# A change to a kernel

A Trainium2 kernel in raw Bass. Each change is traced through the code before it is run; then its result is given, and at the end why.

## The inputs

The reference program's inputs, by name, type and shape:

~~~text
x: float32 [1250, 768]
src: int32 [20000]
dst: int32 [20000]
edge_weight1: float32 [20000, 1]
L0_gnn_W_ah: float32 [768, 768]
L0_gnn_b_ah: float32 [768]
L0_gnn_W0: float32 [768, 768]
L0_gnn_a_src0: float32 [4, 192]
L0_gnn_a_dst0: float32 [4, 192]
L0_gnn_b0: float32 [768]
L0_gnn_W1: float32 [768, 768]
L0_gnn_a_src1: float32 [4, 192]
L0_gnn_a_dst1: float32 [4, 192]
L0_gnn_b1: float32 [768]
L0_gnn_W2: float32 [768, 768]
L0_gnn_a_src2: float32 [4, 192]
L0_gnn_a_dst2: float32 [4, 192]
L0_gnn_b2: float32 [768]
L0_gnn_W_out: float32 [2304, 768]
L0_gnn_b_out: float32 [768]
L0_mix_Wq: float32 [768, 768]
L0_mix_Wk: float32 [768, 768]
L0_mix_Wv: float32 [768, 768]
L0_mix_Wo: float32 [768, 768]
L0_mix_proj: float32 [256, 64]
L0_ffn_q_w: float32 [768, 768]
L0_ffn_q_b: float32 [768]
L0_ffn_k_w: float32 [768, 768]
L0_ffn_k_b: float32 [768]
L0_ffn_ao_w: float32 [768, 768]
L0_ffn_ao_b: float32 [768]
L0_ffn_recipe: float32 [96, 32]
L0_ffn_ctx_pat: float32 [96, 12]
L0_ffn_basis_emb: float32 [32, 768]
L0_ffn_basis_A: float32 [32, 768, 64]
L0_ffn_vout_w: float32 [64, 768]
L0_ffn_vout_b: float32 [768]
L0_ffn_up_w: float32 [768, 384]
L0_ffn_up_b: float32 [384]
L0_ffn_down_w: float32 [384, 768]
L0_ffn_down_b: float32 [768]
L0_ffn_n1_g: float32 [768]
L0_ffn_n1_b: float32 [768]
L0_ffn_n2_g: float32 [768]
L0_ffn_n2_b: float32 [768]
~~~

## The kernel

This version passes the check below. Parts that the changes do not touch are left out, as marked.

~~~python
from contextlib import ExitStack
import concourse.bass as bass
from concourse import mybir
F32 = mybir.dt.float32
I32 = mybir.dt.int32
U32 = mybir.dt.uint32
BF16 = mybir.dt.bfloat16
F32R = mybir.dt.float32r
ALU = mybir.AluOpType
ACT = mybir.ActivationFunctionType
AX = mybir.AxisListType
N, D = 1250, 768
# ... lines 13 to 33 left out
        self.eng, self.sem, self.n, self.i, self.per, self.start = eng, sem, 0, None, 0, 0
# ... lines 35 to 54 left out
def weight_view(w):
    return w.rearrange("(k p) n -> p k n", p=128)
# ... lines 57 to 73 left out
def front(nc, g):
    with ExitStack() as ctx:
        sb = lambda n, s, d=F32: ctx.enter_context(nc.sbuf_tensor(n, s, d))
        ps = lambda n, s: ctx.enter_context(nc.psum_tensor(n, s, F32))
        sem = g.sem
# ... lines 79 to 92 left out
        before = sb("fr_before", [T, T])
# ... lines 94 to 112 left out
        with nc.Block() as block:
            @block.sync
            def _(sp):
# ... lines 116 to 118 left out
                sp.dma_start(wv[:], weight_view(g.mix_Wv)).then_inc(wv_in, 16)
# ... lines 120 to 126 left out
            def _(e):
# ... lines 128 to 138 left out
                with e.Fori(0, NT // 2) as i:
                    for par in range(2):
# ... lines 141 to 147 left out
                        e.tensor_tensor(sl[:, par], stage[:, par], sh[:, par].bitcast(F32), ALU.subtract).then_inc(sl_ok, 1)
                        e.tensor_copy(g.xnT[:, :, bass.ds(n * T, T)], stage[:, par]).then_inc(xnT_ok, 1)
            @block.vector
            def _(e):
# ... lines 152 to 166 left out
                def pair(i):
                    for par in range(2):
                        n = i * 2 + par
                        e.wait_ge(tr_ok, n)
                        e.tensor_scalar(xn[:, par], x[:, n, :], mv[:, n, 0:1], rstd[:, bass.ds(n, 1)],
                                        ALU.subtract, ALU.mult).then_inc(xn_ok, 1)
                        if isinstance(n, int) and n == 1:
                            for k in range(KT):
                                e.wait_ge(wvh_ok, k + 1)
                                e.tensor_tensor(wvl[:, k], wv[:, k], wvh[:, k].bitcast(F32), ALU.subtract).then_inc(wvl_ok, 1)
# ... lines 177 to 194 left out
                seq.step(e.scalar_tensor_tensor(out=idxf[:], in0=key[:, 0:EB], scalar=spare[:], in1=first[:],
                                                op0=ALU.subtract, op1=ALU.mult))
                seq.step(e.tensor_scalar(g.edge_cell[:], idxf[:], spare[:], None, ALU.add))
            @block.scalar
            def _(e):
# ... lines 200 to 202 left out
                def values_out(n):
                    e.wait_ge(v_ok, n + 3)
                    e.activation(g.v[:, n, :].rearrange("p (c h d) -> p c h d", c=2, h=MP)[:, :, :, 0:DH],
                                 vps[0:T, :, 0:HALF].rearrange("p c (h d) -> p c h d", h=MP), ACT.Copy).then_inc(v_out, 1)
                def pair(i):
                    for par in range(2):
# ... lines 209 to 211 left out
                        e.activation(stage[:, par].rearrange("p (c k) t -> p c (k t)", c=2),
                                     tr[:, par, :, 0:3 * T], ACT.Copy).then_inc(st_ok, 1)
                        if is_first(n):
                            e.wait_ge(wv_in, 16)
                            for k in range(KT):
                                e.activation(wvh[:, k], wv[:, k], ACT.Copy).then_inc(wvh_ok, 1)
# ... lines 218 to 265 left out
def mix(nc, g, blocks):
# ... lines 267 to 269 left out
    with ExitStack() as ctx:
        sb = lambda n, s, d=F32: ctx.enter_context(nc.sbuf_tensor("mx_" + n, s, d))
        ps = lambda n, s: ctx.enter_context(nc.psum_tensor("mx_" + n, s, F32))
        sem = lambda n: g.sem("mx_" + n)
# ... lines 274 to 295 left out
        wk_in, wq_in, wo_in, pr_in = sem("wk_in"), sem("wq_in"), sem("wo_in"), sem("pr_in")
# ... lines 297 to 313 left out
        with nc.Block() as block:
            @block.sync
            def _(sp):
# ... lines 317 to 319 left out
                for w, dram, into, used in ((wk, g.mix_Wk, wk_in, None), (wq, g.mix_Wq, wq_in, None)):
                    sp.dma_start(w[:], weight_view(dram)[:, :, 0:128]).then_inc(into, 16)
                sp.dma_start(wo[:], weight_view(g.mix_Wo)).then_inc(wo_in, 16)
                with sp.Fori(1, MP) as m:
                    sp.wait_ge(klin, m)
                    sp.dma_start(wk[:], weight_view(g.mix_Wk)[:, :, bass.ds(m * 128, 128)]).then_inc(wk_in, 16)
                    sp.wait_ge(qlin, m)
                    sp.dma_start(wq[:], weight_view(g.mix_Wq)[:, :, bass.ds(m * 128, 128)]).then_inc(wq_in, 16)
# ... lines 328 to 342 left out
            def _(e):
# ... lines 344 to 431 left out
                e.wait_ge(wo_in, 16)
# ... lines 433 to 457 left out
            def _(e):
                def linear_out(m, which):
# ... lines 460 to 462 left out
                    e.activation(lin[:], LQ[:, 0:N], ACT.Copy, scale=NORM).then_inc(lin_ok, 1)
                def pair(m, last):
                    for t in range(NT):
                        e.wait_ge(kdd, m * NT + t + 1)
                        e.activation(kf[:, t], DD[0:T, (t + 1) % 2, :], ACT.Copy).then_inc(kf_ok, 1)
# ... lines 468 to 475 left out
                    for s in range(NT + 2):
# ... lines 477 to 484 left out
                        if t >= 0:
                            e.wait_ge(qtr, m * NT + t + 1)
                            e.wait_ge(out_ok, m * NT + max(t - 1, 0))
                            e.activation(qfT[:, t % 2].rearrange("p c t -> p (c t)"), TT[:, t % 2, 0:4 * T],
                                         ACT.Copy).then_inc(qfT_ok, 1)
# ... lines 490 to 493 left out
                e.wait_ge(wo_in, 16)
                e.wait_ge(cx_ok, 2 * MP)
                for k in range(KT):
                    e.activation(woh[:, k], wo[:, k], ACT.Copy).then_inc(woh_ok, 1)
                for t in range(NT):
# ... lines 499 to 501 left out
                    e.activation(sh[:, t % 2].rearrange("p (c k) t -> p c (k t)", c=2),
                                 LQ[:, 0:1024].rearrange("p (c n) -> p c n", c=2)[:, :, 0:3 * T], ACT.Copy).then_inc(ost, 1)
            @block.vector
            def _(e):
# ... lines 506 to 511 left out
                e.tensor_tensor(fl[:], fraw[:], fh[:].bitcast(F32), ALU.subtract).then_inc(pdone, 1)
# ... lines 513 to 516 left out
                def split(dst, m, which):
# ... lines 518 to 521 left out
                    for h in range(2):
                        e.tensor_tensor(dst[head[1 - h], h], lin[head[h]], dst[head[h], h].bitcast(F32), ALU.subtract).then_inc(sp_ok, 1)
                diag_of = lambda bank: DD[0:T, bank, 0:256].rearrange("p (t h r) -> p t h r", t=2, h=2)[:, :, :, 0]
                def pair(m, last):
# ... lines 526 to 540 left out
                    e.scalar_tensor_tensor(out=kbias[:], in0=dk[:], scalar=-1.0,
                                           in1=CO[0:T, 0:2].unsqueeze(1).to_broadcast([T, NT, 2]),
                                           op0=ALU.mult, op1=ALU.subtract).then_inc(kb_ok, 1)
# ... lines 544 to 553 left out
                    for s in range(NT + 3):
                        if s < NT:
# ... lines 556 to 559 left out
                            e.scalar_tensor_tensor(out=nb[:, s % 2], in0=qm[:, s % 2], scalar=-1.0, in1=dq[:, s],
                                                   op0=ALU.mult, op1=ALU.subtract).then_inc(nb_ok, 1)
# ... lines 562 to 578 left out
                for k in range(KT):
                    e.wait_ge(woh_ok, k + 1)
                    e.tensor_tensor(wol[:, k], wo[:, k], woh[:, k].bitcast(F32), ALU.subtract).then_inc(wol_ok, 1)
                def low(t):
                    e.wait_ge(ost, t + 1)
                    e.tensor_tensor(sl[:, t % 2].rearrange("p (c k) t -> p c (k t)", c=2),
                                    LQ[:, 0:1024].rearrange("p (c n) -> p c n", c=2)[:, :, 0:3 * T],
                                    sh[:, t % 2].rearrange("p (c k) t -> p c (k t)", c=2).bitcast(F32), ALU.subtract).then_inc(olo, 1)
                low(0)
                for t in range(NT):
                    if t + 1 < NT:
                        low(t + 1)
# ... lines 591 to 595 left out
def lift(nc, g):
    with ExitStack() as ctx:
        sb = lambda n, s, d=F32: ctx.enter_context(nc.sbuf_tensor("li_" + n, s, d))
        ps = lambda n, s: ctx.enter_context(nc.psum_tensor("li_" + n, s, F32))
        sem = lambda n: g.sem("li_" + n)
# ... lines 601 to 634 left out
        hi_ok, wl_ok, started = sem("hi_ok"), sem("wl_ok"), sem("started")
# ... lines 636 to 638 left out
        with nc.Block() as block:
            @block.sync
            def _(sp):
                sp.dma_start(bah[:], g.gnn_b_ah.rearrange("(k p) -> p k", p=128), allow_slow_non_contiguous=True).then_inc(b_in, 16)
                for p in range(2):
                    sp.dma_start(wa[:, p], weight_view(g.gnn_W_ah)[:, :, p * 128:(p + 1) * 128]).then_inc(wa_in[p], 16)
                for i in range(2):
                    sp.dma_start(w[:, i], weight_view(W[i])).then_inc(w_in[i], 16)
                for i in range(GL):
# ... lines 648 to 651 left out
                    if i == 1:
                        sp.wait_ge(watt_ok, 4)
                        sp.dma_start(w[:, 0], weight_view(W[2])).then_inc(w_in[0], 16)
# ... lines 655 to 672 left out
            def _(e):
                for k in range(2, KT):
                    e.wait_ge(x1_mm, k - 1)
                    e.dma_start(wa[:, k % 2], weight_view(g.gnn_W_ah)[:, :, k * 128:(k + 1) * 128]).then_inc(wa_in[2 + k % 2], 16)
                e.wait_ge(x1_ok, KT)
                for l in range(GL):
                    with e.Fori(0, NT // 2) as i:
                        for p in range(2):
# ... lines 681 to 686 left out
                            e.tensor_tensor(xl[:, p], x1T[:, :, cols], xs[:, p].bitcast(F32), ALU.subtract).then_inc(xs_ok, 1)
            @block.tensor
            def _(e):
# ... lines 690 to 721 left out
                for l, layer in enumerate(ORDER):
                    e.wait_ge(wl_ok, l + 1)
                    low = wlow[:, l % 2]
                    with e.Fori(0, NT // 2) as i:
                        for p in range(2):
# ... lines 727 to 730 left out
                            for c in range(2):
                                for k in range(KT):
                                    for x, y in ((xs, HIGH[l]), (xs, low), (xl, HIGH[l])):
# ... lines 734 to 743 left out
            def _(e):
# ... lines 745 to 749 left out
                e.activation(rows[:], A[0:2 * GI, 0:N], ACT.Copy).then_inc(rows_ok, 1)
                e.sem_inc(h_out, 1)
                def high(l):
                    e.wait_ge(w_in[l % 2], (32, 16, 48)[l])
                    e.activation(HIGH[l][:], w[:, l % 2], ACT.Copy).then_inc(hi_ok, 1)
                high(0)
                high(1)
                for l, layer, start, end in ((0, 2, 0, 5), (1, 1, 0, 3), (1, 1, 3, 5), (2, 0, 0, 5)):
                    if start > 0:
                        high(2)
                    with e.Fori(start, end) as i:
                        for p in range(2):
# ... lines 762 to 764 left out
                            e.activation(ho[:, p].rearrange("p (c n) -> p c n", c=2),
                                         (A, B)[p][0:T, 0:1024].rearrange("p (c n) -> p c n", c=2)[:, :, 0:HALF],
                                         ACT.Copy).then_inc(h_out, 1)
# ... lines 768 to 770 left out
                    if l == 0:
                        e.wait_ge(h_mm, NT + 1)
                        e.dma_start(w[:, 0], weight_view(W[0])).then_inc(w_in[0], 16)
# ... lines 774 to 776 left out
                for b, (t0, t1) in enumerate(((0, 4), (4, 8), (8, 10))):
                    ins = e.activation(rows[:, t0 * T:t1 * T], A[0:2 * GI, b * 512:b * 512 + (t1 - t0) * T], ACT.Copy)
                ins.then_inc(uvt_ok, 1)
            @block.vector
            def _(e):
                seq = Tally(e, dve)
                def low(l):
                    e.wait_ge(hi_ok, l + 1)
                    e.tensor_tensor(wlow[:, l % 2], w[:, l % 2], HIGH[l][:].bitcast(F32), ALU.subtract).then_inc(wl_ok, 1)
# ... lines 786 to 797 left out
                for s in range(NT + 1):
# ... lines 799 to 801 left out
                    if s > 0:
                        bank = (B, A)[(s - 1) % 2]
                        e.wait_ge(mt_mm, s)
                        for b, (d0, d1) in enumerate(((0, 4), (4, 8), (8, 10))):
# ... lines 806 to 809 left out
                    if s in (5, 7):
                        low((s - 5) // 2)
# ... lines 812 to 815 left out
                for i in range(GI):
                    if i == 7:
                        low(2)
# ... lines 819 to 829 left out
                seq.mark(e.tensor_tensor(uv[:, :, 0:GI], d_term, m1[:], ALU.subtract))
                seq.settle()
                e.scalar_tensor_tensor(out=uv[:, :, GI:2 * GI], in0=d_term, scalar=0.2, in1=m1[:], op0=ALU.mult,
                                       op1=ALU.subtract).then_inc(uv_ok, 1)
def graph(nc, g):
    RING = 4
    HC = GC + 1
    STEPS = 2 * NT
    LAST = GI // 2 - 1
    def over_pairs(e, pair):
        pair(0)
        with e.Fori(1, LAST) as i:
            pair(i)
        pair(LAST)
    first = lambda i: isinstance(i, int) and i == 0
    last = lambda i: isinstance(i, int) and i == LAST
    with ExitStack() as ctx:
        sb = lambda n, s, d=F32: ctx.enter_context(nc.sbuf_tensor("gr_" + n, s, d))
        ps = lambda n, s: ctx.enter_context(nc.psum_tensor("gr_" + n, s, F32))
        sem = lambda n: g.sem("gr_" + n)
        tile = lambda t: slice(t * T, (t + 1) * T)
        cnt = sb("cnt", [T, NT, N])
        ub, vb = sb("ub", [T, 2, N]), sb("vb", [T, 2, N])
        h = sb("h", [T, 2, NT, HC])
        ring = sb("ring", [T, RING, N])
        bias = sb("bias", [T, GI * GC])
# ... lines 856 to 861 stand in the diff
        den_ok, rec_ok, sc_ok, bi_ok = sem("den_ok"), sem("rec_ok"), sem("sc_ok"), sem("bi_ok")
        uv_in = [sem("uv_in0"), sem("uv_in1")]
        h_in = [sem("h_in0"), sem("h_in1")]
        sent = [sem("sent0"), sem("sent1")]
        ones_ok, loop_ok = sem("ones_ok"), sem("loop_ok")
        a_ok, t_ok, e_ok, p_ok, mm, acc_out, node_ok, dve = (
            sem(n) for n in ("a_ok", "t_ok", "e_ok", "p_ok", "mm", "acc_out", "node_ok", "dve"))
        with nc.Block() as block:
            @block.sync
            def _(sp):
                def fetch(n, p):
                    sp.dma_start(ub[:, p], g.uv[bass.ds(n, 1), :].rearrange("a n -> (a n)").partition_broadcast(T)).then_inc(uv_in[p], 16)
                    sp.dma_start(vb[:, p], g.uv[bass.ds(n + GI, 1), :].rearrange("a n -> (a n)").partition_broadcast(T)).then_inc(uv_in[p], 16)
                    sp.dma_start(h[:, p, :, 0:GC], g.h[bass.ds(n, 1)].rearrange("a (t p) c -> p (a t) c", p=T)).then_inc(h_in[p], 16)
                fetch(0, 0)
                for q in range(NT // 2):
                    sp.dma_start(cnt[:, 2 * q:2 * q + 2], g.table[2 * q * T * N:2 * (q + 1) * T * N].rearrange(
                        "(t p n) o -> p t (n o)", p=T, n=N)).then_inc(cnt_in[q], 16)
                for i, b in enumerate((g.gnn_b0, g.gnn_b1, g.gnn_b2)):
                    sp.dma_start(bias[:, i * D:(i + 1) * D], b.partition_broadcast(T)).then_inc(b_in, 16)
                fetch(1, 1)
                with sp.Fori(0, GI // 2 - 1) as i:
# ... lines 884 to 889 stand in the diff
                nodes = g.node.rearrange("(t p) (i c) -> p t i c", p=T, c=GC)
                e.wait_ge(b_in, 48)
                with e.Fori(0, GI // 2) as i:
                    for p in range(2):
                        n = i * 2 + p
                        e.wait_ge(sc_ok, n + 1)
                        e.tensor_tensor(node[:, p], node[:, p], bias[:, bass.ds(n * GC, GC)].unsqueeze(1).to_broadcast([T, NT, GC]),
                                        ALU.add).then_inc(bi_ok, 1)
                        e.wait_ge(bi_ok, n + 1)
                        e.sem_inc(started, 1)
                        e.tensor_scalar(node[:, p], node[:, p], 0.0, None, ALU.max).then_inc(node_ok, 1)
                        e.wait_ge(node_ok, n + 1)
                        e.sem_inc(started, 1)
                        e.dma_start(nodes[:, :, bass.ds(n, 1), :].rearrange("p t i c -> p t (i c)"), node[:, p]).then_inc(sent[p], 16)
                for s in sent:
                    e.wait_ge(s, 16 * GI // 2)
            @block.scalar
            def _(e):
                def sums(i, j):
                    p, s = j // NT, j % NT
                    if s == 0:
# ... lines 911 to 913 left out
                def take(n):
# ... lines 915 to 917 left out
                    for b in range(5):
                        e.activation(raw[:, 2 * b:2 * b + 2], acc[0:T, b].rearrange("p (d c) -> p d c", d=2)[:, :, 0:HC],
                                     ACT.Copy).then_inc(acc_out, 1)
# ... lines 921 to 937 left out
            def _(e):
# ... lines 939 to 942 left out
                def scale(n, p, turns):
                    e.wait_ge(acc_out, (n + 2) * 5)
                    e.tensor_scalar(den[:], raw[:, :, GC], 1e-16, None, ALU.add).then_inc(den_ok, 1)
# ... lines 946 to 950 left out
                    for d in range(NT):
                        ins = e.tensor_scalar(node[:, p, d], raw[:, d, 0:GC], rec[:, d:d + 1], None, ALU.mult)
# ... lines 953 to 975 left out
                        for s in (2 * q, 2 * q + 1):
                            e.tensor_tensor(cnt[:, s, tile(s)], cnt[:, s, tile(s)], g.ident[0:T, 0:T], ALU.add).then_inc(loop_ok, 1)
                i_is = lambda i, v: isinstance(i, int) and i == v
                loops(0)
                bound(0, 0)
                over_pairs(e, pair)
            @block.tensor
            def _(e):
                e.sem_inc(mm, RING)
                e.sem_inc(acc_out, 5)
                e.wait_ge(ones_ok, 1)
                with e.Fori(0, GI // 2) as i:
                    for j in range(STEPS):
                        p, s = j // NT, j % NT
                        e.wait_ge(p_ok, i * STEPS + j + 1)
                        if s == 0:
                            e.wait_ge(h_in[p], i * 16 + 16)
                        for d in range(NT):
                            if s == 0 and d % 2 == 0:
                                e.wait_ge(acc_out, (i * 2 + p) * 5 + d // 2 + 1)
                            ins = e.matmul(acc[0:T, d // 2, d % 2 * 256:d % 2 * 256 + HC], ring[:, j % RING, tile(d)],
# ... lines 997 to 1016 stand in the diff
        wh_ok, wl_ok, lo_ok = sem("wh_ok"), sem("wl_ok"), sem("lo_ok")
        stats_ok, started = sem("stats_ok"), sem("started")
        in_, sent = [sem("in0"), sem("in1")], [sem("sent0"), sem("sent1")]
        tr_mm, st_ok, mm, xm_ok, pre_ok, x_ok = (sem(n) for n in ("tr_mm", "st_ok", "mm", "xm_ok", "pre_ok", "x_ok"))
        with nc.Block() as block:
            @block.sync
            def _(sp):
# ... lines 1024 to 1035 stand in the diff
                        n, c = i * 2 + (u + 2) // 3, (u + 2) % 3
                        if not last or u < 4:
                            sp.wait_ge(tr_mm, i * 6 + u + 1)
                            third(n, c, u % 2)
                with sp.Fori(0, NT // 2 - 1) as i:
                    pair(i, False)
                pair(NT // 2 - 1, True)
            @block.gpsimd
            def _(e):
                def fetch(n, p):
                    rows = bass.ds(n * T, T)
                    e.dma_start(xt[:, p], g.x[rows, :]).then_inc(in_[p], 16)
                    e.dma_start(mt[:, p], g.mix_out[rows, :]).then_inc(in_[p], 16)
                def pair(i, last):
                    for p in range(2):
                        n = i * 2 + p
                        e.wait_ge(x_ok, n + 1)
                        e.sem_inc(started, 1)
                        e.dma_start(g.xj[bass.ds(n * T, T), :], g.y[:, n, :]).then_inc(sent[p], 16)
                        if not last:
                            fetch(n + 2, p)
# ... lines 1057 to 1064 left out
            def _(e):
# ... lines 1066 to 1072 left out
                def pair(i, last):
                    for u in range(6):
# ... lines 1075 to 1078 left out
                        if c == 0:
                            e.wait_ge(pre_ok, i * 2 + p)
                        for k in range(KT):
                            if k % KC == 0:
                                e.wait_ge(wl_ok, (c * KT + k) // KC + 1)
                            for hf in range(2):
                                for x, w in ((sh, wh), (sh, wl), (sl, wh)):
                                    ins = e.matmul(O[0:T, p, hf, 0:HALF], x[:, u % 2, k], w[:, c * KT + k, hf * HALF:(hf + 1) * HALF],
                                                   start=(c == 0 and k == 0 and x is sh and w is wh),
                                                   stop=(c == 2 and k == KT - 1 and x is sl))
                        ins.then_inc(mm, 1)
                e.sem_inc(pre_ok, 1)
                turn(0, 0)
                with e.Fori(0, NT // 2 - 1) as i:
                    pair(i, False)
                pair(NT // 2 - 1, True)
            @block.scalar
            def _(e):
                def high(i, u):
                    e.wait_ge(tr_mm, i * 6 + u + 1)
                    e.wait_ge(mm, i * 6 + max(u - 1, 0))
# ... lines 1100 to 1106 stand in the diff
                with e.Fori(1, NT // 2) as i:
                    for u in range(6):
                        high(i, u)
            @block.vector
            def _(e):
                def low(i, u):
                    e.wait_ge(st_ok, i * 6 + u + 1)
                    e.tensor_tensor(sl[:, u % 2].rearrange("p (b k) t -> p b (k t)", b=2), TR[:, u % 2, :, 0:3 * T],
                                    sh[:, u % 2].rearrange("p (b k) t -> p b (k t)", b=2).bitcast(F32), ALU.subtract).then_inc(lo_ok, 1)
                low(0, 0)
                for c in range(KO // KC):
                    e.wait_ge(wh_ok, c + 1)
                    e.tensor_tensor(wl[:, c * KC:(c + 1) * KC], raw[:, c % 2], wh[:, c * KC:(c + 1) * KC].bitcast(F32),
                                    ALU.subtract).then_inc(wl_ok, 1)
                e.wait_ge(b_in, 16)
                low(0, 1)
                def finish(n, p, i):
                    e.wait_ge(in_[p], i * 32 + 32)
                    e.tensor_tensor(xt[:, p], xt[:, p], mt[:, p], ALU.add).then_inc(xm_ok, 1)
                    e.wait_ge(mm, 3 * n + 3)
                    e.tensor_tensor(tmp[:, p].rearrange("p (c n) -> p c n", c=2), O[0:T, p, :, 0:HALF],
# ... lines 1128 to 1136 left out
                def pair(i, last):
                    for u in range(6):
                        if not last or u < 4:
                            low(i, u + 2)
# ... lines 1141 to 1146 left out
def route(nc, g):
# ... lines 1148 to 1154 left out
    with ExitStack() as ctx:
        sb = lambda n, s, d=F32: ctx.enter_context(nc.sbuf_tensor("ro_" + n, s, d))
        ps = lambda n, s: ctx.enter_context(nc.psum_tensor("ro_" + n, s, F32))
        sem = lambda n: g.sem("ro_" + n)
# ... lines 1159 to 1193 left out
        with nc.Block() as block:
# ... lines 1195 to 1216 left out
            def _(e):
                e.memset(ones[:], 1.0).then_inc(ones_ok, 1)
                e.memset(vs[:], 0.0).then_inc(ones_ok, 1)
                with e.Fori(0, NT // 2) as i:
                    for p in range(2):
# ... lines 1222 to 1226 left out
                        e.tensor_tensor(g.nTl[:, :, cols], stage[:, p], g.nTh[:, :, cols].bitcast(F32), ALU.subtract).then_inc(nT_ok, 1)
            @block.vector
            def _(e):
# ... lines 1230 to 1254 left out
                for t in range(NT):
                    e.tensor_scalar(g.y[:, t], g.y[:, t], mv[:, t, 0:1], rstd[:, t:t + 1], ALU.subtract, ALU.mult).then_inc(y_ok, 1)
# ... lines 1257 to 1260 left out
                def centre(n, p):
                    e.tensor_scalar(z[:, p], g.y[:, n, :], mv2[:, n, 0:1], rstd[:, bass.ds(n, 1)],
                                    ALU.subtract, ALU.mult).then_inc(z_ok, 1)
# ... lines 1264 to 1311 left out
            def _(e):
# ... lines 1313 to 1320 left out
                def pair(i):
                    for p in range(2):
# ... lines 1323 to 1330 left out
                        e.activation(selT[:], S2[0:NN, 0:T], ACT.Copy).then_inc(selT_ok, 1)
# ... lines 1332 to 1341 left out
                def turn_values(n):
                    e.wait_ge(vsT_mm, n + 1)
                    e.activation(vsT[:], S2[0:RANK, 128:128 + T], ACT.Copy).then_inc(vsT_ok, 1)
# ... lines 1345 to 1423 left out
def attend(nc, g):
    STEPS = 2 * NT
# ... lines 1426 to 1428 left out
    PW = 256
    with ExitStack() as ctx:
        sb = lambda n, s, d=F32: ctx.enter_context(nc.sbuf_tensor("at_" + n, s, d))
        ps = lambda n, s: ctx.enter_context(nc.psum_tensor("at_" + n, s, F32))
        sem = lambda n: g.sem("at_" + n)
        qw, wql = shared(nc, sb, ("at_qw", [128, KT, 128], F32), ("wql", [128, KT, 128], F32R))
        kw, wkl = shared(nc, sb, ("at_kw", [128, KT, 128], F32), ("wkl", [128, KT, 128], F32R))
        qb, kb = sb("qb", [128, KT]), sb("kb", [128, KT])
        wqh, wkh = sb("wqh", [128, KT, 128], F32R), sb("wkh", [128, KT, 128], F32R)
        qf = kf = sb("qkf", [128, N])
        qq, kh, kl = sb("qq", [128, 2, N], F32R), sb("kh", [128, 2, N], F32R), sb("kl", [128, 2, N], F32R)
        nmax, part, sums, rc = sb("nmax", [T, 2]), sb("part", [T, SLOTS, 3]), sb("sums", [T, SLOTS]), sb("rc", [T, SLOTS])
        A = sb("A", [T, 2, N])
        ph, pl = sb("ph", [T, 2, NT, PW], F32R), sb("pl", [T, 2, NT, PW], F32R)
        zeros = sb("zeros", [T, PW - 2 * T])
        vraw = sb("vraw", [T, NT, 128])
        vp = sb("vp", [T, NT, 2, 128], F32R)
        twice = sb("twice", [128, DH])
        ot = sb("ot", [128, 2, PW])
        S, O = ps("S", [128, 2, 3, 512]), ps("O", [128, 2, 512])
        b_in, qw_in, kw_in, ws_ok = sem("b_in"), sem("qw_in"), sem("kw_in"), sem("ws_ok")
# ... lines 1450 to 1455 stand in the diff
        s_mm, max_ok, exp_ok, tt_mm, at_v, at_a, av_mm, rc_ok, ao_ok = (
            sem(n) for n in ("s_mm", "max_ok", "exp_ok", "tt_mm", "at_v", "at_a", "av_mm", "rc_ok", "ao_ok"))
        def over_pairs(e, pair):
            with e.Fori(0, MP - 1) as m:
                pair(m, False)
            pair(MP - 1, True)
        def turned(dst, u, b):
            t0, t1 = BANK[b]
            return (dst[:, u // 2 % 2, t0:t1, u % 2 * T:(u % 2 + 1) * T],
                    S[0:T, u % 2, b, 0:(t1 - t0) * T].rearrange("p (t s) -> p t s", s=T))
        with nc.Block() as block:
            @block.sync
            def _(sp):
                sp.dma_start(qw[:], weight_view(g.ffn_q_w)[:, :, 0:128]).then_inc(qw_in, 16)
                sp.dma_start(kw[:], weight_view(g.ffn_k_w)[:, :, 0:128]).then_inc(kw_in, 16)
                for dst, v in ((qb, g.ffn_q_b), (kb, g.ffn_k_b)):
                    sp.dma_start(dst[:], v.rearrange("(k p) -> p k", p=128), allow_slow_non_contiguous=True).then_inc(b_in, 16)
                sp.dma_start(vraw[:], node_view(g.v_dram)[:, :, 0:128]).then_inc(v_in, 16)
                with sp.Fori(1, MP) as m:
                    sp.wait_ge(vp_ok, m * 4)
                    sp.dma_start(vraw[:], node_view(g.v_dram)[:, :, bass.ds(m * 128, 128)]).then_inc(v_in, 16)
                    sp.wait_ge(q_mm, m)
                    sp.wait_ge(k_mm, m)
                    sp.dma_start(qw[:], weight_view(g.ffn_q_w)[:, :, bass.ds(m * 128, 128)]).then_inc(qw_in, 16)
                    sp.dma_start(kw[:], weight_view(g.ffn_k_w)[:, :, bass.ds(m * 128, 128)]).then_inc(kw_in, 16)
            @block.gpsimd
            def _(e):
                def weights(m):
                    for w, into, high, low, used in ((qw, qw_in, wqh, wql, q_mm), (kw, kw_in, wkh, wkl, k_mm)):
                        e.wait_ge(into, m * 16 + 16)
                        e.wait_ge(used, m)
                        e.sem_inc(started, 1)
                        e.tensor_copy(high[:], w[:]).then_inc(ws_ok, 1)
                        e.wait_ge(ws_ok, m * 4 + (1 if w is qw else 3))
                        e.tensor_tensor(low[:], w[:], high[:].bitcast(F32), ALU.subtract).then_inc(ws_ok, 1)
                def values(m, h):
# ... lines 1492 to 1496 left out
                    e.wait_ge(vp_ok, m * 4 + 2 * h + 1)
                    e.tensor_tensor(vp[:, :, h, DH:128], vraw[:, :, halves[h]], vp[:, :, h, 0:DH].bitcast(F32), ALU.subtract).then_inc(vp_ok, 1)
                    e.wait_ge(vp_ok, m * 4 + 2 * h + 2)
                    e.sem_inc(started, 1)
                def pair(m, last):
                    e.wait_ge(kf_ok, m + 1)
                    e.sem_inc(started, 1)
                    e.tensor_copy(kh[halves[1], 1], kf[halves[1]]).then_inc(k1_ok, 1)
                    e.wait_ge(k1_ok, m * 4 + 1)
                    for h in (1, 0):
                        e.tensor_tensor(kl[halves[h], 1], kf[halves[1]], kh[halves[1], 1].bitcast(F32), ALU.subtract).then_inc(k1_ok, 1)
                        e.wait_ge(k1_ok, m * 4 + 3 - h)
                    e.sem_inc(started, 1)
                    e.tensor_copy(kh[halves[0], 1], kf[halves[1]]).then_inc(k1_ok, 1)
                    e.wait_ge(k1_ok, m * 4 + 4)
                    values(m, 1)
                    if not last:
                        weights(m + 1)
                        values(m + 1, 0)
                e.memset(zeros[:], 0.0).then_inc(z_ok, 1)
                e.tensor_copy(twice[0:DH], g.ident[0:DH, 0:DH]).then_inc(tw_ok, 1)
# ... lines 1518 to 1524 stand in the diff
            def _(e):
                def linear(high, low, slot, free=None):
                    for b in range(3):
                        if free is not None:
                            e.wait_ge(at_v, free + b + 1)
                        for k in range(KT):
                            cols = slice(b * CS, b * CS + CW)
                            for w, x in ((high, g.nTh), (high, g.nTl), (low, g.nTh)):
                                ins = e.matmul(S[:, slot, b, 0:CW], w[:, k], x[:, k, cols], start=(k == 0 and w is high and x is g.nTh),
                                               stop=(k == KT - 1 and w is low))
                    return ins
                def scores(u, free=None):
                    h = u // NT
                    q = qq[:, h, u % NT * T:(u % NT + 1) * T]
                    for b in range(3):
                        if free is not None:
                            e.wait_ge(at_v, free + b + 1)
                        cols = slice(b * CS, b * CS + CW)
                        e.matmul(S[0:T, u % 2, b, 0:CW], q, kh[:, h, cols], start=True, stop=False)
                        ins = e.matmul(S[0:T, u % 2, b, 0:CW], q, kl[:, h, cols], start=False, stop=True)
# ... lines 1545 to 1563 left out
                def pair(m, last):
# ... lines 1565 to 1569 left out
                    for u in range(STEPS):
                        for b in range(3):
                            e.wait_ge(exp_ok, 3 * (m * STEPS + u) + b + 1)
                            for t in range(*BANK[b]):
                                c = t - BANK[b][0]
                                ins = e.transpose(S[0:T, u % 2, b, c * T:(c + 1) * T], A[:, u % 2, t * T:(t + 1) * T], g.ident[0:T, 0:T])
                            ins.then_inc(tt_mm, 1)
                        if u >= 2:
                            values(m, u // 2 - 1, u % 2)
                        if u >= 4 and u % 2 == 0:
                            finals(m, u // 2 - 2)
                        free = 3 * (m * STEPS + u)
                        if u + 2 == NT:
                            e.wait_ge(k1_ok, 4 * m + 4)
                        if u + 2 < STEPS:
                            scores(u + 2, free)
                        elif not last:
                            high, low, done, c = ((wqh, wql, q_mm, 2), (wkh, wkl, k_mm, 4))[u + 2 - STEPS]
                            e.wait_ge(ws_ok, 4 * (m + 1) + c)
                            linear(high, low, u % 2, free).then_inc(done, 1)
                    for part in range(2):
                        values(m, NT - 1, part)
                    for gr in (NT - 2, NT - 1):
# ... lines 1593 to 1601 stand in the diff
            def _(e):
                def wide(out, slot, rows, fn, **kw):
                    e.activation(out[:, 0:3 * CS].rearrange("p (b n) -> p b n", b=3), S[rows, slot, :, 0:CS], fn, **kw)
                    return e.activation(out[:, 3 * CS:N], S[rows, slot, 2, CS:CW], fn, **kw)
                def queries(m):
                    e.wait_ge(q_mm, m + 1)
                    e.wait_ge(k1_ok, 4 * m)
                    e.wait_ge(k0v_ok, 3 * m)
                    wide(qf, 0, slice(0, 128), ACT.Identity, bias=qb[:, bass.ds(m, 1)], scale=DH ** -0.5).then_inc(qf_ok, 1)
                def keys(m):
                    e.wait_ge(k_mm, m + 1)
                    e.wait_ge(qs_ok, 4 * m + 4)
                    wide(kf, 1, slice(0, 128), ACT.Identity, bias=kb[:, bass.ds(m, 1)]).then_inc(kf_ok, 1)
                    e.wait_ge(kf_ok, m + 1)
                    e.activation(kh[halves[1], 0], kf[halves[0]], ACT.Copy).then_inc(k0a_ok, 1)
                def pair(m, last):
                    for s in range(STEPS + 1):
                        u = s - 1
                        if u >= 0:
                            if u % 2 == 0:
                                e.wait_ge(av_mm, m * NT + max(u // 2 - 1, 0))
                            for b in range(3):
                                e.wait_ge(tt_mm, 3 * (m * STEPS + u) + b + 1)
                                e.activation(*turned(ph, u, b), ACT.Copy).then_inc(at_a, 1)
                        if s < STEPS:
                            e.wait_ge(max_ok, m * STEPS + s + 1)
                            e.wait_ge(tt_mm, 3 * (m * STEPS + max(s - 1, 0)))
                            e.wait_ge(rc_ok, m * STEPS + max(s - 3, 0))
                            for b in range(3):
                                n = CW if b == 2 else CS
                                e.activation(A[:, s % 2, b * CS:b * CS + n], S[0:T, s % 2, b, 0:n], ACT.Exp,
                                             bias=nmax[:, s % 2:s % 2 + 1], accum_out=part[:, s % SLOTS, b:b + 1]).then_inc(exp_ok, 1)
                        if s == STEPS - 1 and not last:
# ... lines 1635 to 1640 stand in the diff
                over_pairs(e, pair)
            @block.vector
            def _(e):
                def queries(m):
                    e.wait_ge(qf_ok, m + 1)
                    for h in range(2):
                        e.tensor_copy(qq[halves[h], h], qf[halves[h]]).then_inc(qs_ok, 1)
                    e.wait_ge(qs_ok, 4 * m + 2)
                    for h in range(2):
                        e.tensor_tensor(qq[halves[1 - h], h], qf[halves[h]], qq[halves[h], h].bitcast(F32), ALU.subtract).then_inc(qs_ok, 1)
                def keys(m):
                    e.wait_ge(kf_ok, m + 1)
                    e.tensor_copy(kh[halves[0], 0], kf[halves[0]]).then_inc(k0v_ok, 1)
                    e.wait_ge(k0v_ok, 3 * m + 1)
                    for h in range(2):
                        e.tensor_tensor(kl[halves[h], 0], kf[halves[0]], kh[halves[0], 0].bitcast(F32), ALU.subtract).then_inc(k0v_ok, 1)
                def pair(m, last):
                    for s in range(STEPS + 4):
                        if s < STEPS:
                            e.wait_ge(s_mm, m * STEPS + s + 1)
                            e.tensor_reduce(nmax[:, s % 2:s % 2 + 1], S[0:T, s % 2, :, 0:CW], AX.XY, ALU.max,
                                            negate=True).then_inc(max_ok, 1)
                        u = s - 1
                        if 0 <= u < STEPS:
                            for b in range(3):
                                e.wait_ge(at_a, 3 * (m * STEPS + u) + b + 1)
                                out, transposed = turned(pl, u, b)
                                e.tensor_tensor(out, transposed, turned(ph, u, b)[0].bitcast(F32), ALU.subtract).then_inc(at_v, 1)
                            c = u % SLOTS
                            e.wait_ge(exp_ok, 3 * (m * STEPS + u) + 3)
                            e.tensor_reduce(sums[:, c:c + 1], part[:, c], AX.X, ALU.add).then_inc(sums_ok, 1)
                            e.wait_ge(sums_ok, m * STEPS + u + 1)
                            e.reciprocal(rc[:, c:c + 1], sums[:, c:c + 1]).then_inc(rc_ok, 1)
                        if s == STEPS and not last:
                            queries(m + 1)
                        if s == STEPS + 1 and not last:
                            keys(m + 1)
                        if s % 2 == 0 and s >= 4:
                            gr = s // 2 - 2
                            e.wait_ge(av_mm, m * NT + gr + 1)
                            e.tensor_copy(ot[:, gr % 2, 0:2 * T], O[:, 0, 0:2 * T]).then_inc(ot_ok, 1)
                        if s % 2 == 1 and s >= 5:
                            gr = s // 2 - 2
                            e.wait_ge(f_mm, m * NT + gr + 1)
                            for c in range(2):
                                u = 2 * gr + c
                                e.wait_ge(rc_ok, m * STEPS + u + 1)
# ... lines 1688 to 1693 stand in the diff
                        e.tensor_copy(x[:, p, :, 2 * T:PW], zeros[:].unsqueeze(1).to_broadcast([T, NT, PW - 2 * T])).then_inc(pad_ok, 1)
                e.tensor_scalar(qb[:], qb[:], DH ** -0.5, None, ALU.mult).then_inc(qb_ok, 1)
                queries(0)
                keys(0)
                over_pairs(e, pair)
def tail(nc, g):
    def over_tiles(e, pair):
        pair(0)
        with e.Fori(1, NT // 2 - 1) as i:
            pair(i)
        pair(NT // 2 - 1)
    inside = lambda n, least=0: not isinstance(n, int) or least <= n < NT
    with ExitStack() as ctx:
        sb = lambda n, s, d=F32: ctx.enter_context(nc.sbuf_tensor("ta_" + n, s, d))
        ps = lambda n, s: ctx.enter_context(nc.psum_tensor("ta_" + n, s, F32))
        sem = lambda n: g.sem("ta_" + n)
        wo, wu, wd = sb("wo", [128, KT, D]), sb("wu", [128, KT, FF]), sb("wd", [128, FJ, D])
        woh, wol = sb("woh", [128, KT, D], F32R), sb("wol", [128, KT, D], F32R)
        wdh, wdl = sb("wdh", [128, FJ, D], F32R), sb("wdl", [128, FJ, D], F32R)
        x2 = sb("x2", [T, NT, D])
        bo, bd = sb("bo", [T, D]), sb("bd", [T, D])
# ... lines 1715 to 1724 left out
        wo_in, w_in, b_in = [sem("wo_in0"), sem("wo_in1")], sem("w_in"), sem("b_in")
# ... lines 1726 to 1734 left out
        with nc.Block() as block:
            @block.sync
            def _(sp):
                for c in range(2):
                    ks = slice(c * KT // 2, (c + 1) * KT // 2)
                    sp.dma_start(wo[:, ks], weight_view(g.ffn_ao_w)[:, ks]).then_inc(wo_in[c], 16)
# ... lines 1741 to 1745 left out
                sp.dma_start(wd[:], weight_view(g.ffn_down_w)).then_inc(w_in, 16)
                sp.dma_start(wu[:], weight_view(g.ffn_up_w)).then_inc(w_in, 16)
# ... lines 1748 to 1764 left out
            def _(e):
                def pair(i):
                    for p in range(2):
# ... lines 1768 to 1775 left out
                        e.tensor_tensor(ul[:, p], uT[:, p], uh[:, p].bitcast(F32), ALU.subtract).then_inc(ul_ok, 1)
# ... lines 1777 to 1838 left out
            def _(e):
                def high(n):
# ... lines 1841 to 1843 left out
                    e.activation(staged(sh[:, n % 2]), TR[:, n % 2, :, 0:3 * T], ACT.Copy).then_inc(st_ok, 1)
                high(0)
                for k in range(KT):
                    e.wait_ge(wo_in[k // 3], 16)
                    e.activation(woh[:, k], wo[:, k], ACT.Copy).then_inc(woh_ok, 1)
                for n in range(1, NT):
                    high(n)
                    if n == 3:
                        e.wait_ge(w_in, 32)
                        e.activation(wdh[:], wd[:], ACT.Copy).then_inc(wdh_ok, 1)
# ... lines 1854 to 1878 left out
            def _(e):
                seq = Tally(e, dve)
                def low(n):
                    e.wait_ge(st_ok, n + 1)
                    e.tensor_tensor(staged(sl[:, n % 2]), TR[:, n % 2, :, 0:3 * T], staged(sh[:, n % 2]).bitcast(F32),
                                    ALU.subtract).then_inc(lo_ok, 1)
                low(0)
                for k in range(KT):
                    e.wait_ge(woh_ok, k + 1)
                    e.tensor_tensor(wol[:, k], wo[:, k], woh[:, k].bitcast(F32), ALU.subtract).then_inc(wol_ok, 1)
                low(1)
                e.wait_ge(b_in, 80)
                for n in range(NT):
                    p = n % 2
                    if n + 2 < NT:
                        low(n + 2)
# ... lines 1895 to 1903 left out
                    if n == 4:
                        e.wait_ge(wdh_ok, 1)
                        for j in range(FJ):
                            e.tensor_tensor(wdl[:, j], wd[:, j], wdh[:, j].bitcast(F32), ALU.subtract).then_inc(wdl_ok, 1)
# ... lines 1908 to 1914 left out
                def centre(n, p):
                    if inside(n - 2):
                        e.wait_ge(zt_mm, n - 1)
                    e.tensor_scalar(z[:, p], x2[:, n, :], mv[:, n, 0:1], rstd[:, bass.ds(n, 1)],
                                    ALU.subtract, ALU.mult).then_inc(z_ok, 1)
# ... lines 1920 to 1941 left out
def graph_transformer_layer(
# ... lines 1943 to 1960 left out
    gnn_W_out: bass.AP,
# ... lines 1962 to 1988 left out
):
# ... lines 1990 to 2007 left out
    g.gnn_W_out = gnn_W_out
# ... lines 2009 to 2043 left out
    g.sem = lambda n: nc.alloc_semaphore(name=n)
# ... lines 2045 to 2084 left out
~~~

## The check

Each version is built for the chip and then run in the instruction-level simulator with its race detector on. The run must end, and the outputs must be finite and agree with the reference within bounds. A version can fail by a data race, a semaphore race, a deadlock, NaN or inf, wrong values, a read of memory that it has not written, or a refusal by the build. The simulator fills memory that was never written with NaN and refuses most reads of bytes that still belong to an earlier tile. The race detector takes semaphore waits and drains, with what follows from them, as order. Queue order serves between TensorE's matmuls and transposes, except in the row-tile case below; on another engine it does not order a compute instruction's write after an earlier compute instruction's read, whatever the distance. It also counts as data races, when nothing orders them, two engines on one PSUM bank and 32-partition quadrant, reads included; two matmuls from different row tiles of one tiling mode into one bank and quadrant; and two Pool instructions in which different Q7 cores both read or both write the same 16 partitions, the cores being counted from each operand's start partition. A wait on an engine's compute instruction covers its earlier compute instructions. Most reads of SBUF or PSUM bytes last written under another tensor's name are refused, padding included.

## Change 1, to the kernel above

~~~diff
--- before.py
+++ after.py
@@ -856,6 +856,8 @@
         node = sb("node", [T, 2, NT, GC])
         raw = sb("raw", [T, NT, HC])
         den, rec = sb("den", [T, NT]), sb("rec", [T, NT])
+        wo_raw = g.raw_weights = first_weights(nc, sb)
+        wo_in = sem("wo_in")
         acc = ps("acc", [128, 5, 512])
         cnt_in, b_in = [sem(f"cnt_in{q}") for q in range(NT // 2)], sem("b_in")
         started = sem("started")
@@ -884,6 +886,8 @@
                     for p in range(2):
                         sp.wait_ge(mm, (i * 2 + (p + 1)) * NT + RING)
                         fetch(i * 2 + p + 2, p)
+                sp.dma_start(wo_raw[:].rearrange("p c k n -> p (c k) n"), weight_view(g.gnn_W_out)[:, 0:2 * KC]).then_inc(wo_in, 16)
+                sp.wait_ge(wo_in, 16)
             @block.gpsimd
             def _(e):
                 e.memset(h[:, :, :, GC:HC], 1.0).then_inc(ones_ok, 1)
@@ -997,20 +1001,25 @@
                                            h[:, p, s], start=(s == 0 and d % 2 == 0), stop=(s == NT - 1 and d % 2 == 1),
                                            skip_group_check=True)
                         ins.then_inc(mm, 1)
+KC = 3
+RAW_AT = 194 * 1024
+def first_weights(nc, sb):
+    sb("gap", [128, (RAW_AT - nc.sbuf_base) // 4])
+    return sb("first_weights", [128, 2, KC, D])
 def join(nc, g):
     KO = GL * KT
-    KC = 3
     with ExitStack() as ctx:
         sb = lambda n, s, d=F32: ctx.enter_context(nc.sbuf_tensor("jo_" + n, s, d))
         ps = lambda n, s: ctx.enter_context(nc.psum_tensor("jo_" + n, s, F32))
         sem = lambda n: g.sem("jo_" + n)
         wh, wl = sb("wh", [128, KO, D], F32R), sb("wl", [128, KO, D], F32R)
-        raw = sb("raw", [128, 2, KC, D])
         node = sb("node", [T, 2, D])
         xt, mt = sb("xt", [T, 2, D]), sb("mt", [T, 2, D])
         bias = sb("bias", [T, D])
         sh, sl = sb("sh", [128, 2, KT, T], F32R), sb("sl", [128, 2, KT, T], F32R)
         tmp = sb("tmp", [T, 2, D])
+        first_weights(nc, sb)
+        raw = g.raw_weights
         TR, O = ps("TR", [128, 2, 2, 512]), ps("O", [128, 2, 2, 512])
         raw_in, b_in = [sem("raw_in0"), sem("raw_in1")], sem("b_in")
         nd_in = [sem("nd_in0"), sem("nd_in1")]
@@ -1024,12 +1033,10 @@
                 def third(n, c, p):
                     sp.dma_start(node[:, p], g.node[bass.ds(n * T, T), c * D:(c + 1) * D]).then_inc(nd_in[p], 16)
                 third(0, 0, 0)
-                for c in range(KO // KC):
-                    if c >= 2:
-                        sp.wait_ge(wl_ok, c - 1)
+                third(0, 1, 1)
+                for c in range(2, KO // KC):
+                    sp.wait_ge(wl_ok, c - 1)
                     sp.dma_start(raw[:, c % 2], weight_view(g.gnn_W_out)[:, c * KC:(c + 1) * KC]).then_inc(raw_in[c % 2], 16)
-                    if c == 0:
-                        third(0, 1, 1)
                 sp.dma_start(bias[:], g.gnn_b_out.partition_broadcast(T)).then_inc(b_in, 16)
                 def pair(i, last):
                     for u in range(6):
@@ -1100,7 +1107,8 @@
                     e.activation(sh[:, u % 2].rearrange("p (b k) t -> p b (k t)", b=2), TR[:, u % 2, :, 0:3 * T], ACT.Copy).then_inc(st_ok, 1)
                 high(0, 0)
                 for c in range(KO // KC):
-                    e.wait_ge(raw_in[c % 2], 16 * (c // 2 + 1))
+                    if c >= 2:
+                        e.wait_ge(raw_in[c % 2], 16 * (c // 2))
                     e.activation(wh[:, c * KC:(c + 1) * KC], raw[:, c % 2], ACT.Copy).then_inc(wh_ok, 1)
                 for u in range(1, 6):
                     high(0, u)
@@ -1450,6 +1458,7 @@
         q_mm, k_mm, qf_ok, kf_ok, qb_ok = sem("q_mm"), sem("k_mm"), sem("qf_ok"), sem("kf_ok"), sem("qb_ok")
         qs_ok, k0v_ok, k0a_ok, k1_ok = sem("qs_ok"), sem("k0v_ok"), sem("k0a_ok"), sem("k1_ok")
         started = sem("started")
+        w0_ok = sem("w0_ok")
         z_ok, pad_ok, tw_ok, v_in, vp_ok, ot_ok, f_mm, sums_ok = (
             sem(n) for n in ("z_ok", "pad_ok", "tw_ok", "v_in", "vp_ok", "ot_ok", "f_mm", "sums_ok"))
         halves = [slice(0, DH), slice(DH, 128)]
@@ -1518,7 +1527,6 @@
                 e.wait_ge(tw_ok, 1)
                 e.tensor_copy(twice[DH:128], g.ident[DH:128, DH:128]).then_inc(tw_ok, 1)
                 e.wait_ge(tw_ok, 2)
-                weights(0)
                 values(0, 0)
                 over_pairs(e, pair)
             @block.tensor
@@ -1593,9 +1601,8 @@
                         finals(m, gr)
                 e.wait_ge(tw_ok, 2)
                 e.wait_ge(pad_ok, 4)
-                e.wait_ge(ws_ok, 2)
+                e.wait_ge(ws_ok, 4)
                 linear(wqh, wql, 0).then_inc(q_mm, 1)
-                e.wait_ge(ws_ok, 4)
                 linear(wkh, wkl, 1).then_inc(k_mm, 1)
                 over_pairs(e, pair)
             @block.scalar
@@ -1635,6 +1642,9 @@
                             queries(m + 1)
                     if not last:
                         keys(m + 1)
+                for into, high, raw in ((qw_in, wqh, qw), (kw_in, wkh, kw)):
+                    e.wait_ge(into, 16)
+                    e.activation(high[:], raw[:], ACT.Copy).then_inc(w0_ok, 1)
                 e.wait_ge(qb_ok, 1)
                 queries(0)
                 keys(0)
@@ -1688,6 +1698,9 @@
                                 e.tensor_scalar(g.ao[:, u % NT, bass.ds(m * 128 + u // NT * DH, DH)], O[0:T, 1, c * DH:(c + 1) * DH],
                                                 rc[:, u % SLOTS:u % SLOTS + 1], None, ALU.mult).then_inc(ao_ok, 1)
                 e.wait_ge(b_in, 32)
+                for i, (high, raw, low) in enumerate(((wqh, qw, wql), (wkh, kw, wkl))):
+                    e.wait_ge(w0_ok, i + 1)
+                    e.tensor_tensor(low[:], raw[:], high[:].bitcast(F32), ALU.subtract).then_inc(ws_ok, 2)
                 e.wait_ge(z_ok, 1)
                 for x in (ph, pl):
                     for p in range(2):
~~~

### Trace

1. The diff, hunk by hunk.
- `graph` allocations: adds SBUF `wo_raw` (`gr_first_weights`, [128, 2, 3, 768] fp32) behind a pad `gr_gap`, and semaphore `gr_wo_in`.
- `graph` sync: a final DMA of `gnn_W_out` chunks 0 and 1 into `wo_raw`, then a wait on `wo_in`.
- Module level: `KC`, `RAW_AT`, `first_weights`; `join` drops `jo_raw`, reserves `jo_gap` and `jo_first_weights`, and uses `raw = g.raw_weights`.
- `join` sync: the raw loads start at c = 2; `third(0, 1, 1)` moves up.
- `join` scalar: the `raw_in` waits only for c >= 2, value `16 * (c // 2)`.
- `attend`: new semaphore `w0_ok`.
- `attend` gpsimd: `weights(0)` removed.
- `attend` tensor: one wait `ws_ok >= 4` before both first `linear` calls.
- `attend` scalar: copies `qw` to `wqh` and `kw` to `wkh`, each incrementing `w0_ok`.
- `attend` vector: writes `wql`, `wkl`, each incrementing `ws_ok` by 2.

2. Constants. D = 768 gives KT = 6, N = 1250 with NT = 10 gives T = 125, three `gnn_b` biases give GL = 3, so KO = 18 and KO // KC = 6. `GI * GC` = 3·768 = 2304.

3. Space in `join`. Is the pad size positive, and does the tensor fit? Before the pad, per partition: `wh`, `wl` 2·18·768·4 = 110,592; `node`, `xt`, `mt`, `tmp` 4·6,144 = 24,576; `bias` 3,072; `sh`, `sl` 2·6,000 = 12,000; total 150,240. `RAW_AT` is 198,656, leaving 48,416 bytes for whatever lies below. The end is 198,656 + 18,432 = 217,088, under the 229,376 bytes (224 KiB) that the Trainium skill, "SBUF — State Buffer", gives per partition. The old `join` held 168,672 of its own. The global allocations (`g.y` alone is 30,720) and the base are left out, so the total cannot be formed.

4. Space in `graph`. `cnt` 50,000, `ub` and `vb` 20,000, `ring` 20,000, `bias` 9,216; `h`, `node`, `raw` are at most 5·10·256·4 = 51,200 since two HC columns fit a 512-column bank. The sum stays near 150,500 at worst, no more than in `join` to within a few hundred bytes.

5. The new load. The destination is [128, 6, 768] and the source `weight_view(...)[:, 0:6]` is [128, 6, 768]; both fp32, no cast, legal on SP. Slot 0 receives k = 0..2 and slot 1 k = 3..5, which matches `raw[:, c % 2]` for c = 0, 1. `sp.wait_ge(wo_in, 16)` holds SP until the data has landed, before the block ends. No other engine in `graph` names `wo_raw`.

6. Name and ownership. Who wrote the bytes that `join` reads first, and under which name? The DMA writes `gr_first_weights`; `join` reads through `g.raw_weights`, the same handle, so writer and reader agree. `jo_gap` and `jo_first_weights` are never read or written. The other `join` tensors lie below `RAW_AT`, so none overwrites the chunk. The handle's context has closed when `graph` returns; how the builder treats such a handle is left out, and the Trainium skill does not say.

7. `join` counts. Scalar: c = 0, 1 wait for nothing; c = 2 needs `raw_in[0] >= 16`, c = 3 `raw_in[1] >= 16`, c = 4 `raw_in[0] >= 32`, c = 5 `raw_in[1] >= 32`. SP loads c = 2, 4 on `raw_in[0]` and c = 3, 5 on `raw_in[1]`, so each value is met by exactly the right load. Overwrite of a slot: c = 2 waits `wl_ok >= 1`, the vector's read of slot 0, which followed `wh_ok >= 1`, the scalar's read. c = 4 waits `wl_ok >= 3`, which follows the scalar's wait for 16, so the second increment is ordered after that wait. `third(0, 1, 1)` writes `node[:, 1]`, untouched so far.

8. `attend`, first split. Scalar waits `qw_in >= 16`, writes `wqh`; waits `kw_in >= 16`, writes `wkh`. Vector waits `w0_ok >= 1`, reads `qw`, `wqh`, writes `wql`, taking `ws_ok` to 2; then `w0_ok >= 2` and `ws_ok` to 4. All operands are SBUF from partition 0, and F32R outputs through `ACT.Copy` and `ALU.subtract` take the form used for `woh` and `wol`. An increment of 2 from a compute instruction has no rule quoted against it in the printed code; its acceptance rests on the builder.

9. Aliasing of `qw` with `wql`. `shared` gives the pair by code that is left out; the shapes suggest the same bytes. The vector op reads `qw` and writes `wql` element for element over identical ranges, after the scalar read through `w0_ok`. SP reloads `qw` after `q_mm >= 1`, which follows `ws_ok >= 4`, so the reload trails every read.

10. Deadlock? Scalar's copies need only DMAs. Vector's subtracts need `b_in` and `w0_ok`; its later `qb_ok` comes before scalar's wait for it is needed by anything the vector awaited. Tensor needs `tw_ok`, `pad_ok`, `ws_ok`, all reachable. The chain has no cycle.

11. Waits that went with `weights(0)`: `qw_in >= 16`, `q_mm >= 0`, `ws_ok >= 1`, `kw_in >= 16`, `k_mm >= 0`, `ws_ok >= 3`, and two increments of `started`. Does anything wait on `started`? No printed line does; lines 1492 to 1496 and 1545 to 1569 are left out, and `started` appears only as an increment between Pool instructions. `values(0, 0)` now follows `e.wait_ge(tw_ok, 2)`, which covers the earlier Pool instructions.

12. `ws_ok` now has two incrementing engines. Can Pool's increments mix with the vector's? `weights(1)` waits `qw_in >= 32` and `q_mm >= 1`; `q_mm` = 1 follows tensor's `ws_ok >= 4`, which can only be the vector's 2 + 2. Then the copy gives 5, wait 4 + 1 = 5, subtract 6; the key copy gives 7, wait 7, subtract 8. Tensor at m = 0 waits 4 + 2 = 6 and 4 + 4 = 8. For m + 1 = 2: 9, 10, 11, 12 against waits 10 and 12. The last pair skips `weights`. Could the key copy's increment satisfy the wait for 6 in place of the query subtract? That needs two Pool instructions completing out of order, with `wait_ge(into)`, `wait_ge(used)` and `sem_inc(started)` between them; these lines are untouched by the diff, and a wait on an engine's compute instruction covers its earlier compute instructions.

13. Pool's overwrite of `wqh` in `weights(1)` against the scalar write and vector read: ordered through `q_mm >= 1`, and `wkh` through `k_mm >= 1`, both downstream of `ws_ok >= 4`. The `qw_in` wait for 16 is on scalar, and the next increment follows `q_mm >= 1`, downstream of it.

14. Weighing. No fault follows from the printed lines. The riskiest new access is the scalar read of `raw[:, 0]` in `join` with no wait, closed by `sp.wait_ge(wo_in, 16)` at the end of `graph` and by reading under the writer's name. Remaining doubts are unseen: the pad size in `join`, the closed handle, and the increment of 2. The version is expected to pass.

Verdict before the run: it passes the check (chance of passing: 66 in 100).

### Result

The version passed the check.

## Why change 1 passed

A near version read memory that it had not written, or went out of bounds:

~~~text
RuntimeError: Attempt to read data for sbuf tensor jo_first_weights (id: 121) accessed memory that's potentially conflicting with
  - li_junk (line 598, 
~~~

From that version to this one:

~~~diff
--- before.py
+++ after.py
@@ -857,5 +857,5 @@
         raw = sb("raw", [T, NT, HC])
         den, rec = sb("den", [T, NT]), sb("rec", [T, NT])
-        wo_raw = first_weights(nc, sb)
+        wo_raw = g.raw_weights = first_weights(nc, sb)
         wo_in = sem("wo_in")
         acc = ps("acc", [128, 5, 512])
@@ -1019,5 +1019,6 @@
         sh, sl = sb("sh", [128, 2, KT, T], F32R), sb("sl", [128, 2, KT, T], F32R)
         tmp = sb("tmp", [T, 2, D])
-        raw = first_weights(nc, sb)
+        first_weights(nc, sb)
+        raw = g.raw_weights
         TR, O = ps("TR", [128, 2, 2, 512]), ps("O", [128, 2, 2, 512])
         raw_in, b_in = [sem("raw_in0"), sem("raw_in1")], sem("b_in")
~~~

The riskiest place is the prefetch of `gnn_W_out` chunks 0 and 1 across two blocks: the sync engine loads them at the end of `graph`, and in `join` the scalar engine reads `raw[:, c % 2]` for c = 0, 1 with no `raw_in` wait. Time order comes from `sp.wait_ge(wo_in, 16)`. Ownership comes from `wo_raw = g.raw_weights = first_weights(nc, sb)` and `raw = g.raw_weights`, which make writer and reader the same tensor.

The deciding rule is the check's own: most reads of SBUF or PSUM bytes last written under another tensor's name are refused. The near version had `raw = first_weights(nc, sb)` in `join`, a fresh tensor `jo_first_weights`. The loop `for c in range(2, KO // KC)` writes nothing under that name before the copy for c = 0, so that read was refused. The message names the tensor read and lists `li_junk` first among earlier owners; it is cut off, and `gr_first_weights` is likely among the rest. The bare call `first_weights(nc, sb)` now only reserves 18,432 bytes. Behaviour on the chip is not run.

The trace in hindsight. The forecast was right. Step 6 decided it: writer and reader share the handle `g.raw_weights`; step 5's `sp.wait_ge(wo_in, 16)` supplies the order. Step 4's bound of 51,200 holds: `h`, `node` and `raw` have 2 + 2 + 1 slots of NT = 10 rows, and with HC = GC + 1 ≤ 256 they take at most 51,120 bytes. Steps 2, 3, 9 and 11 rested on left-out lines or inferred constants. The pass settles, for build and simulator, the pad size, the closed handle and the increment of 2.

To carry over. When a load moves into an earlier block and its consumer's wait is dropped, check that the later block reads through the handle the DMA wrote, not a new tensor at the same address, and that the DMA's semaphore is waited on before the earlier block ends.
